# A change to a kernel

A Trainium2 kernel in raw Bass. Each change is traced through the code before it is run; then its result is given, and at the end why.

## The inputs

From the reference program:

~~~python
kernel_name = 'mk_adaln_d1_jaxref_r8_800b0b'
~~~

The reference program's inputs, by name, type and shape:

~~~text
L0_attn_hidden: float32 [4, 1024, 128]
L0_attn_norm1_w: float32 [128]
L0_attn_norm2_w: float32 [128]
L0_attn_g_wq: float32 [128, 128]
L0_attn_g_kv_down: float32 [128, 32]
L0_attn_g_k_up: float32 [32, 32]
L0_attn_g_v_up: float32 [32, 32]
L0_attn_g_wo: float32 [128, 128]
L0_attn_l_wq: float32 [128, 128]
L0_attn_l_wk: float32 [128, 32]
L0_attn_l_wv: float32 [128, 32]
L0_attn_l_wo: float32 [128, 128]
L0_ffn_wqkv: float32 [2, 128, 1536]
L0_ffn_q_scale: float32 [2, 64]
L0_ffn_k_scale: float32 [2, 64]
L0_ffn_wo: float32 [2, 512, 128]
L0_ffn_ln_g: float32 [2, 128]
L0_ffn_ln_b: float32 [2, 128]
L0_ffn_w1: float32 [2, 128, 682]
L0_ffn_b1: float32 [2, 682]
L0_ffn_w2: float32 [2, 341, 128]
L0_ffn_b2: float32 [2, 128]
L0_c: float32 [4, 128]
L0_wmod: float32 [128, 768]
~~~

## The kernel

This version passes the check below. Parts that the changes do not touch are left out, as marked.

~~~python
from contextlib import ExitStack
import numpy as np
import concourse.bass as bass
from concourse import mybir
F32 = mybir.dt.float32
F32R = mybir.dt.float32r
BF16 = mybir.dt.bfloat16
ALU = mybir.AluOpType
ACT = mybir.ActivationFunctionType
AX = mybir.AxisListType.X
P = 128
B, S, D = 4, 1024, 128
TILES = S // P
BANK = 512
HEADS, KV_HEADS, HEAD_DIM = 16, 4, 8
GROUP = HEADS // KV_HEADS
PAIRS = HEAD_DIM // 2
QK_HEADS = HEADS + KV_HEADS
QK_COLS = HEAD_DIM * QK_HEADS
V_COLS = KV_HEADS * HEAD_DIM
QKV_COLS = QK_COLS + V_COLS
LATENT = 32
PAIR = 2
WINDOW_A = 32
SPAN_A = P + WINDOW_A
PARTS = 4
V_PAD = 32
ROPE_BASES = (1e6, 1e4)
ATT_EPS = 1e-6
LN_EPS = 1e-5
DEPTH, FH, FD = 2, 8, 64
INNER = FH * FD
WIN = 64
SPAN_F = P + WIN
HID = 341
HID_BLOCKS = [(0, 128), (128, 128), (256, 85)]
QK_SCALE = 8.0
F_EPS = 1e-5
VF_STRIDE = FD + 1
VF_MOVE = 96
VF_COLS = (FH - 1) * VF_STRIDE + VF_MOVE
ROOTS_AND_EXP = "natural_log_exp_and_others"
class Chain:
    def __init__(self, engine, steps):
        self.engine, self.steps, self.counts = engine, steps, {}
        self.last = steps
    def did(self, instruction, signal=None):
        self.last = self.steps if signal is None else signal
        self.counts[self.last] = self.counts.get(self.last, 0) + 1
        instruction.then_inc(self.last, 1)
    def settle(self):
        self.engine.wait_ge(self.last, self.counts[self.last])
class Scope:
    def __init__(self, nc, prefix):
        self.nc, self.prefix, self.stack, self.sems = nc, prefix, ExitStack(), []
    def __enter__(self):
        self.stack.__enter__()
        return self
    def __exit__(self, *exc):
        return self.stack.__exit__(*exc)
    def sb(self, name, shape, dtype=F32):
        return self.stack.enter_context(self.nc.sbuf_tensor(f"{self.prefix}_{name}", shape, dtype))
    def sem(self, name):
        s = self.stack.enter_context(self.nc.semaphore(f"{self.prefix}_{name}"))
        self.sems.append(s)
        return s
    def clear_semaphores(self):
        with self.nc.Block() as block:
            @block.sync
            def _(sp):
                for s in self.sems:
                    sp.sem_clear(s)
def flat(t):
    return t.rearrange("p a b -> p (a b)")
def widen(ap, shape):
    return ap.to_broadcast(shape)
def newton_step(engine, chain, out, tmp, root, x, signal):
    chain.did(engine.tensor_tensor(tmp, root, root, ALU.mult))
    chain.settle()
    chain.did(engine.tensor_tensor(tmp, tmp, x, ALU.mult))
    chain.settle()
    chain.did(engine.tensor_scalar(tmp, tmp, -0.5, 1.5, ALU.mult, ALU.add))
    chain.settle()
    chain.did(engine.tensor_tensor(out, root, tmp, ALU.mult), signal)
def prepare(nc, psum, dram, keep, att):
    with Scope(nc, "prep") as k:
        loaded, dve_steps, act_steps = k.sem("loaded"), k.sem("dve_steps"), k.sem("act_steps")
        folded_in_psum, sig_ready, table_ready = k.sem("folded"), k.sem("sig"), k.sem("table")
        kv_up = k.sb("kv_up", [LATENT, 2 * V_COLS])
        kv_down_t = k.sb("kv_down_t", [LATENT, D])
        cond = k.sb("cond", [D, B])
        sig = k.sb("sig", [D, B])
        loads = [
            (keep.ident[:], dram["identity"]), (keep.eps[:], dram["eps"]), (keep.part[:], dram["part"]),
            (keep.wmod[:], dram["wmod"]),
            (keep.w_qkv[0][:, 0:QK_COLS].rearrange("p (d h) -> p d h", h=QK_HEADS)[:, :, 0:HEADS],
             dram["g_wq"]),
            (keep.w_qkv[1][:], dram["l_wqkv"]),
            (keep.w_o[0][:], dram["g_wo"]), (keep.w_o[1][:], dram["l_wo"]),
            (keep.norm_w[:], dram["norm_w"]),
            (keep.rope_a[:], dram["rope_a"]), (keep.local_mask[:], dram["local_mask"]),
            (keep.causal_mask[:], dram["causal_mask"]),
            (kv_up[:], dram["kv_up"]), (kv_down_t[:], dram["kv_down_t"]), (cond[:], dram["cond"]),
        ]
        with nc.Block() as block:
            @block.sync
            def _(sp):
                for dst, src in loads:
                    sp.dma_start(dst, src).then_inc(loaded, 16)
            @block.tensor
            def _(pe):
                pe.wait_ge(loaded, 16 * len(loads))
                nc.tensor.matmul(psum[:, 0:2 * V_COLS], kv_down_t[:], kv_up[:],
                                 start=True, stop=True).then_inc(folded_in_psum, 1)
            @block.scalar
            def _(act):
                act.wait_ge(loaded, 16 * len(loads))
                act.activation(sig[:], cond[:], ACT.Exp, scale=-1.0).then_inc(sig_ready, 1)
            @block.vector
            def _(dve):
                c = Chain(dve, dve_steps)
                dve.wait_ge(loaded, 16 * len(loads))
                c.did(nc.vector.tensor_copy(keep.ident_bf[:], keep.ident[:]))
                dve.wait_ge(sig_ready, 1)
                c.did(nc.vector.tensor_scalar_add(sig[:], sig[:], 1.0))
                c.settle()
                c.did(nc.vector.reciprocal(sig[:], sig[:]))
                c.settle()
                c.did(nc.vector.tensor_tensor(keep.silu[:], cond[:], sig[:], ALU.mult))
                dve.wait_ge(folded_in_psum, 1)
                k_cols = keep.w_qkv[0][:, 0:QK_COLS].rearrange("p (d h) -> p d h", h=QK_HEADS)
                c.did(nc.vector.tensor_copy(k_cols[:, :, HEADS:QK_HEADS],
                                            psum[:, 0:V_COLS].rearrange("p (d h) -> p d h", h=KV_HEADS)))
                c.did(nc.vector.tensor_copy(keep.w_qkv[0][:, QK_COLS:QKV_COLS], psum[:, V_COLS:2 * V_COLS]))
            @block.gpsimd
            def _(pool):
                pool.memset(keep.xs[:, :, 0:1], 0.0)
                pool.memset(keep.xs[:, :, S:S + 2], 0.0)
                v5 = att.v[:].rearrange("p e t (g c) -> p e t g c", g=KV_HEADS)
                pool.memset(v5[:, :, :, :, HEAD_DIM:HEAD_DIM + 1], 1.0)
                pool.memset(v5[:, :, :, :, HEAD_DIM + 1:], 0.0)
                pool.memset(att.k_stack[:].bitcast(F32), 0.0)
        k.clear_semaphores()
def attention_pair(nc, psum, dram, keep, k, pair):
    sb, sem = k.sb, k.sem
    h, nrm = (sb(n, [P, PAIR, TILES, D]) for n in ("h", "nrm"))
    ht = sb("ht", [P, PAIR, S])
# ... lines 148 to 159 left out
    E_BUFS = 4
# ... lines 161 to 166 left out
    o_rec = sb("o_rec", [P, TILES // 2, GROUP])
    x_loaded = sem("x_loaded")
    cond_rep_ready, mod_in_psum, mod_copied = sem("cond_rep_s"), sem("mod_in_psum"), sem("mod_copied")
    row_sq_ready, row_root_ready = sem("row_sq_s"), sem("row_root_s")
    h_ready, sq_ready = sem("h_ready"), sem("sq_ready")
    rows_normed, h1_ready, x1_ready, n1_ready = (sem(n) for n in ("rows_normed", "h1_ready", "x1_ready", "n1_ready"))
    xr_ready, xrt_in_psum, ht_ready = sem("xr_ready"), sem("xrt_in_psum"), sem("ht_ready")
    qkv_in_psum, qk_sq_ready, mean_sq_ready = sem("qkv_in_psum"), sem("qk_sq"), sem("mean_sq_s")
    qk_root_ready, rnorm_ready = sem("qk_root"), sem("rnorm_s")
    qk_copied, v_ready, rot_ready, qkt_in_psum = sem("qk_copied"), sem("v_ready"), sem("rot_ready"), sem("qkt_in_psum")
    hi_ready, lo_ready = sem("hi_ready"), sem("lo_ready")
    gathered = [sem("gathered0"), sem("gathered1")]
    scores_done, exp_done, pv_done = sem("scores"), sem("exp"), sem("pv")
    masked, masked_rest = sem("masked"), sem("masked_rest")
    ot_copied, o_in_psum, o_ready = sem("ot_copied"), sem("o_s"), sem("o_ready")
    onT_in_psum, onT_copied, wo_in_psum = sem("onT"), sem("onT_copied"), sem("wo")
    n_ready, nt_in_psum = sem("n_ready"), sem("nt")
    act_steps, dve_steps, pool_steps = sem("act_steps"), sem("dve_steps"), sem("pool_steps")
    x = keep.xres[:].rearrange("p (q e) t d -> p q e t d", e=PAIR)[:, pair]
    state = keep.xs[:].rearrange("p (q e) s -> p q e s", e=PAIR)[:, pair]
    gate_b = keep.gate_b[:].rearrange("p (q e) d -> p q e d", e=PAIR)[:, pair]
    v4 = v[:].rearrange("p e t (g c) -> p e t g c", g=KV_HEADS)
    ps2 = lambda bank: psum[:, bank * BANK:(bank + 2) * BANK]
    qkv_tiles = psum[:, 2 * BANK:6 * BANK].rearrange("p (t c) -> p t c", t=TILES)
    qk_ps = qkv_tiles[:, :, 0:QK_COLS]
    XR_BANK, QT_BANK, KT_BANK, ON_BANK, WO_BANK = (0, 6), (0, 2), (6, 4), (0, 4), (2, 6)
    CHUNK = BANK
    GLOBAL_ORDER = ([0, 3, 2, 1], [0, 7, 6, 5, 4, 3, 2, 1])
    def closes_bank(a, kt, cc):
        return kt == (GLOBAL_ORDER[cc][-1] if a == 0 else 4 * cc + 3)
# ... lines 197 to 209 left out
    UNITS = [units(0), units(1)]
    STEPS = [2, 1]
# ... lines 212 to 216 left out
    def is_masked(a, unit):
        return a == 1 or unit[3] == unit[2] * P
# ... lines 219 to 221 left out
    def opens_bank(a, kt, ch, cc):
        return (kt == 0 and ch == cc) if a == 0 or cc == 0 else kt == 3
    DVE_HEADS = 3
    def mask_window(engine, n, h0, h1):
        width = UNITS[1][n][4]
        heads = probs[:, (unit0[1] + n) % E_BUFS, h0:h1, 0:width]
        return engine.tensor_tensor(heads, heads, widen(keep.local_mask[:, 0:1, 0:width], [P, h1 - h0, width]),
                                    ALU.mult)
    row = lambda e, i: widen(mod[:, e, i * D:(i + 1) * D].rearrange("p (o d) -> p o d", o=1), [P, TILES, D])
    def scale_and_shift(engine, c, rows, e, scale_row, shift_row, signal):
        c.did(engine.tensor_tensor(rows[:, e], rows[:, e], row(e, scale_row), ALU.mult))
        c.settle()
        c.did(engine.tensor_tensor(rows[:, e], rows[:, e], row(e, shift_row), ALU.add), signal)
    def add_gated(engine, c, e, signal=None):
        c.did(engine.tensor_tensor(h[:, e], h[:, e], row(e, 2), ALU.mult))
        c.settle()
        c.did(engine.tensor_tensor(x[:, e], x[:, e], h[:, e], ALU.add), signal)
    with nc.Block() as block:
        @block.sync
        def _(sp):
            for e in range(PAIR):
                sp.dma_start(x[:, e], dram["hidden"][pair, e]).then_inc(x_loaded, 16)
            for n in range(2 * n_heads):
                a, e, g = n // n_heads, n % n_heads // KV_HEADS, n % KV_HEADS
                slot = n % 2
                if g == 0:
                    sp.wait_ge(hi_ready, 2 * (PAIR * a + e + 1))
                    sp.wait_ge(lo_ready, 2 * (PAIR * a + e + 1))
                if n >= 2:
                    sp.wait_ge(scores_done, min(n - 1, n_heads) * steps_per_head[0] +
                               max(n - 1 - n_heads, 0) * steps_per_head[1])
                rows = slice(g * P // KV_HEADS, (g + 1) * P // KV_HEADS)
                for part, src in enumerate((q_hi, q_lo, q_hi, q_lo)):
                    sp.dma_start(q_stack[part::PARTS, slot, :].bitcast(F32),
                                 src[rows, e, :].bitcast(F32)).then_inc(gathered[slot], 16)
                for head in range(GROUP):
                    sp.dma_start(k_stack[32 * head:32 * head + 32, slot, head, :].bitcast(F32),
                                 k_parts[rows, e, :].bitcast(F32)).then_inc(gathered[slot], 16)
        PER_GATHER = 16 * (PARTS + GROUP)
        @block.gpsimd
        def _(pool):
            c = Chain(pool, pool_steps)
            pool.wait_ge(rows_normed, 1)
            scale_and_shift(pool, c, h, 1, 1, 0, h1_ready)
            for i in range(2 * PAIR):
                e = i % PAIR
                pool.wait_ge(qk_root_ready, i + 1)
                newton_step(pool, c, rnorm[:, e], refine[:, e], root[:, e], mean_sq[:, e], rnorm_ready)
            for n, (e, g, kt, q0, width, ch) in enumerate(UNITS[1]):
                pool.wait_ge(exp_done, step0[1] + (n + 1) * STEPS[1])
                mask_window(pool, n, DVE_HEADS, GROUP).then_inc(masked_rest, 1)
            pool.wait_ge(h_ready, 1 + 2 * PAIR)
            add_gated(pool, c, 1, x1_ready)
            pool.wait_ge(rows_normed, 2)
            scale_and_shift(pool, c, nrm, 1, 4, 3, n1_ready)
        @block.tensor
        def _(pe):
            T = nc.tensor
# ... lines 280 to 286 left out
            for a in range(2):
                for e in range(PAIR):
                    pe.wait_ge(xr_ready, PAIR * a + e + 1)
                    for t in range(TILES):
                        ins = T.transpose(psum[:, XR_BANK[e] * BANK + t * P:XR_BANK[e] * BANK + (t + 1) * P],
                                          nrm[:, e, t, :], keep.ident[:])
                        if t % 4 == 3:
                            ins.then_inc(xrt_in_psum, 1)
# ... lines 295 to 303 left out
                for e in range(PAIR):
# ... lines 305 to 308 left out
                    for t in range(TILES):
                        T.transpose(psum[:, q0 + t * P:q0 + (t + 1) * P], rot2[:, e, t, 0:P], keep.ident[:])
                    for t in range(TILES):
                        ins = T.transpose(psum[:, k0 + t * P:k0 + (t + 1) * P], k_rep[:, e, t, :], keep.ident[:])
# ... lines 313 to 315 left out
                def back_transpose(i):
                    pe.wait_ge(ot_copied, i + 1)
                    if i >= 2:
                        pe.wait_ge(o_ready, i - 1)
                    cc = i % 2
                    for t in range(4):
                        ins = T.transpose(psum[:, (6 + cc) * BANK + t * P:(6 + cc) * BANK + (t + 1) * P],
                                          o_t[:, cc * BANK + t * P:cc * BANK + (t + 1) * P], keep.ident[:])
                    ins.then_inc(o_in_psum, 1)
# ... lines 325 to 350 left out
                LAG = 3
# ... lines 352 to 403 left out
        def _(act):
# ... lines 405 to 407 left out
            for e in range(PAIR):
                act.activation(cond_rep[:, e], widen(silu[:, e:e + 1], [P, P]), ACT.Copy).then_inc(cond_rep_ready, 1)
            def inverse_root(out, in_, signal):
                c.did(act.activation(out, in_, ACT.Ln))
                c.settle()
                c.did(act.activation(out, out, ACT.Exp, scale=-0.5), signal)
            def row_roots(turn):
                for e in range(PAIR):
                    act.wait_ge(row_sq_ready, PAIR * turn + e + 1)
                    inverse_root(row_root[:, e], row_sq[:, e], row_root_ready)
# ... lines 418 to 482 left out
        def _(dve):
            c = Chain(dve, dve_steps)
            V = nc.vector
            def refine_root(e):
                newton_step(dve, c, rstd[:, e], row_refine[:, e], row_root[:, e], row_sq[:, e], None)
                c.settle()
            def row_statistics(e):
                for t in range(TILES):
                    c.did(V.bn_stats(stats[:, e, t, :], x[:, e, t, :]))
                c.settle()
                for t in range(TILES):
                    c.did(V.bn_aggr(mv[:, e, t, :], stats[:, e, t, :]))
                c.settle()
                c.did(V.tensor_scalar(row_sq[:, e], mv[:, e, :, 1], LN_EPS, None, ALU.add), row_sq_ready)
            def layernorms(dst, turn, scale_row, shift_row, signal):
                for e in (1, 0):
                    dve.wait_ge(row_root_ready, PAIR * (turn + 1))
                    refine_root(e)
                    for t in range(TILES):
                        c.did(V.tensor_scalar(dst[:, e, t, :], x[:, e, t, :], mv[:, e, t, 0:1], rstd[:, e, t:t + 1],
                                              ALU.subtract, ALU.mult), rows_normed if e == 1 and t == TILES - 1 else None)
                c.settle()
                scale_and_shift(V, c, dst, 0, scale_row, shift_row, signal)
# ... lines 506 to 581 left out
                def copy_chunk(i, n):
                    ch = i % 2
                    dve.wait_ge(pv_done, unit0[a] + n + 1)
                    if i >= 2:
                        dve.wait_ge(o_in_psum, i - 1)
                    c.did(V.tensor_copy(o_t[:, ch * BANK:(ch + 1) * BANK],
                                        psum[:, (4 + ch) * BANK:(5 + ch) * BANK]), ot_copied)
                def normalise(i):
                    e, r = divmod(i - a * n_chunks, n_chunks // PAIR)
                    g, cc = r // 2, r % 2
                    dve.wait_ge(o_in_psum, i + 1)
                    src = psum[:, (6 + cc) * BANK:(7 + cc) * BANK].rearrange("p (t h c) -> p t h c", t=4, h=GROUP)
                    c.settle()
                    c.did(V.reciprocal(o_rec[:], src[:, :, :, HEAD_DIM]))
                    c.settle()
                    dst = o[:, e, 4 * cc:4 * cc + 4, g * GROUP * HEAD_DIM:(g + 1) * GROUP * HEAD_DIM]
                    c.did(V.tensor_tensor(dst.rearrange("p t (h d) -> p t h d", h=GROUP), src[:, :, :, 0:HEAD_DIM],
                                          widen(o_rec[:].rearrange("p t (h o) -> p t h o", o=1),
                                                [P, 4, GROUP, HEAD_DIM]), ALU.mult), o_ready)
# ... lines 601 to 632 left out
            c.settle()
    k.clear_semaphores()
def attention_half(nc, psum, dram, keep):
    with Scope(nc, "att") as k:
        k.k_stack = k.sb("k_stack", [P, 2, GROUP, S], F32R)
        k.v = k.sb("v", [P, PAIR, TILES, KV_HEADS * V_PAD])
        prepare(nc, psum, dram, keep, k)
        with nc.Fori(0, B // PAIR) as pair:
            attention_pair(nc, psum, dram, keep, k, pair)
class Kept:
    pass
def keep_tensors(nc, stack):
    keep = Kept()
    sb = lambda n, shape, dt=F32: stack.enter_context(nc.sbuf_tensor(n, shape, dt))
    keep.ident, keep.ident_bf = sb("ident", [P, P]), sb("ident_bf", [P, P], BF16)
    keep.eps = sb("epsilons", [P, 2])
    keep.part = sb("part", [P, 2])
    keep.wmod = sb("wmod", [P, 6 * D])
    keep.w_qkv = [sb(f"w_qkv{a}", [P, QKV_COLS]) for a in range(2)]
    keep.w_o = [sb(f"w_o{a}", [P, D]) for a in range(2)]
    keep.norm_w = sb("norm_w", [P, 2])
    keep.rope_a = sb("rope_a", [P, 2, 2, TILES, HEAD_DIM])
    keep.local_mask, keep.causal_mask = sb("local_mask", [P, 1, SPAN_A]), sb("causal_mask", [P, 1, P])
    keep.silu = sb("silu", [D, B])
    keep.gate_b = sb("gate_b", [P, B, D])
    keep.xres = sb("xres", [P, B, TILES, D])
    keep.xs = sb("xs", [P, B, S + 2])
    return keep
def load_layer(nc, dram, k, layer):
# ... lines 662 to 670 left out
    loaded, tables = k.layer_loaded, k.tables_done
    k_pairs = k.k_t[:].rearrange("p (i j) t -> p i j t", j=2)
    with nc.Block() as block:
        @block.sync
        def _(sp):
            for dst, src in loads:
                sp.dma_start(dst, src).then_inc(loaded, 16)
        @block.gpsimd
        def _(pool):
            pool.memset(k.max_t[:], 0.0)
            pool.memset(k.v[:, :, 0:FH * VF_STRIDE].rearrange("p t (h c) -> p t h c", h=FH)[:, :, :, FD:FD + 1], 1.0)
            pool.memset(k.v[:, :, FH * VF_STRIDE:], 0.0)
        @block.vector
        def _(dve):
            nc.vector.memset(k_pairs[FD:P, :, 0, :], 0.0)
            nc.vector.memset(k_pairs[0:FD, :, 1, :], 0.0)
            dve.wait_ge(loaded, 16 * len(loads))
            nc.vector.tensor_copy(k.band_bf[:], band)
            nc.vector.tensor_copy(flat(k.pick[:]), pick)
            h = FD // 2
            base_sin, sin = (tab[:].rearrange("p t (i d) -> p t i d", i=2) for tab in (k.base_sin, k.sin))
            scale = k.qk_scale[:].rearrange("p (o i d) -> p o i d", o=1, i=2)
            nc.vector.tensor_tensor(k.cos[:], k.base_cos[:],
                                    widen(k.qk_scale[:].rearrange("p (o d) -> p o d", o=1), [P, TILES, 2 * FD]),
                                    ALU.mult).then_inc(tables, 1)
            for lo in (0, h):
                other = h - lo
                nc.vector.tensor_tensor(sin[:, :, :, lo:lo + h], base_sin[:, :, :, lo:lo + h],
                                        widen(scale[:, :, :, other:other + h], [P, TILES, 2, h]),
                                        ALU.mult).then_inc(tables, 1)
    with nc.Block() as block:
        @block.sync
        def _(sp):
            sp.sem_clear(loaded)
            sp.sem_clear(tables)
FFN_SIGNALS = {
# ... lines 707 to 715 left out
STEP_SIGNALS = ["act_steps", "dve_steps", "pool_steps"]
DVE_NORM = 10
def scale_heads(engine, chain, k, t, h0, h1, signal):
    r = k.rot[:, t % 2, h0 * FD:h1 * FD].rearrange("p (h d) -> p h d", d=FD)
    rn = k.rnorm[:, t % 2, h0:h1].rearrange("p (h o) -> p h o", o=1)
    chain.did(engine.tensor_tensor(r, r, widen(rn, [P, h1 - h0, FD]), ALU.mult), signal)
def ffn_pair(nc, psum, keep, k, pair):
    state = keep.xs[:].rearrange("p (q e) s -> p q e s", e=PAIR)[:, pair]
    signals_before = [{name: e * FFN_SIGNALS[name] for name in FFN_SIGNALS} for e in range(PAIR)]
    g = k.signals
    bank = lambda i, n=1: psum[:, i * BANK:(i + n) * BANK]
    HN_BANK, Y_BANK = (3, 6), (4, 5)
    slot = BANK // 2
    def score_cols(t):
        return (WIN if t == 0 else 0), SPAN_F
    def st_width(kt):
        return min(SPAN_F, S - kt * P)
    with nc.Block() as block:
        @block.tensor
        def _(pe):
            T = nc.tensor
# ... lines 737 to 755 left out
                def qk_transposes(t):
                    pe.wait_ge(g["qk_rotated"], before["qk_rotated"] + t + 1)
                    pe.wait_ge(g["k_rotated"], before["k_rotated"] + t + 1)
                    if t >= 1:
                        pe.wait_ge(g["qkt_copied"], before["qkt_copied"] + t)
                    elif e == 1:
                        pe.wait_ge(g["hn_ready"], before["hn_ready"])
                        pe.wait_ge(g["xn_ready"], before["xn_ready"])
                    for i in range(8):
                        ins = T.transpose(psum[:, 6 * BANK + i * P:6 * BANK + (i + 1) * P],
                                          k.rot[:, t % 2, i * P:(i + 1) * P], keep.ident[:])
                    ins.then_inc(g["qkt_in_psum"], 1)
# ... lines 768 to 789 left out
                def max_transpose(t):
                    pe.wait_ge(g["neg_ready"], before["neg_ready"] + t + 1)
                    if t >= 2:
                        pe.wait_ge(g["mt_copied"], before["mt_copied"] + t - 1)
                    T.transpose(bank(4 + t % 2).bitcast(BF16)[0:FH, 0:P], k.neg_max[:, t, :],
                                keep.ident_bf[:]).then_inc(g["mt_in_psum"], 1)
# ... lines 796 to 803 left out
                def key_scores(kt, hf):
                    w = st_width(kt)
                    pe.wait_ge(g["mt_copied"], before["mt_copied"] + min(kt + 2, TILES))
                    if kt >= 1:
                        pe.wait_ge(g["masked"], before["masked"] + 2 * kt + hf - 1)
                    for i in range(4):
                        head = 4 * hf + i
                        out = psum[:, 2 * hf * BANK + i * slot:2 * hf * BANK + i * slot + w]
                        T.matmul(out, k.k_t[:, head, kt * P:(kt + 1) * P], k.q_t[:, head // 2, kt * P:kt * P + w],
                                 start=True, stop=False)
                        ins = T.matmul(out, k.pick[:, head, :], k.max_t[:, kt * P:kt * P + w], start=False, stop=True)
                    ins.then_inc(g["st_in_psum"], 1)
# ... lines 816 to 831 left out
                def out_transposes(t):
                    pe.wait_ge(g["o_normed"], before["o_normed"] + 2 * t + 2)
                    if t >= 1:
                        pe.wait_ge(g["ot_copied"], before["ot_copied"] + t)
                    for i in range(4):
                        ins = T.transpose(psum[:, 6 * BANK + i * P:6 * BANK + (i + 1) * P],
                                          k.o[:, t % 2, i * P:(i + 1) * P], keep.ident[:])
                    ins.then_inc(g["ot_in_psum"], 1)
                def project_out(c):
                    pe.wait_ge(g["ot_copied"], before["ot_copied"] + 4 * c + 4)
                    if c >= 1:
                        pe.wait_ge(g["resid_done"], before["resid_done"] + c)
                        pe.wait_ge(g["xn_ready"], before["xn_ready"] + c)
                    for i in range(4):
                        ins = T.matmul(bank(7), k.w_o[:, i, :], k.o_t[:, i, :], start=i == 0, stop=i == 3)
                    ins.then_inc(g["wo_in_psum"], 1)
                def x_transposes(c):
                    pe.wait_ge(g["resid_done"], before["resid_done"] + c + 1)
                    for i in range(4):
                        t = 4 * c + i
                        ins = T.transpose(psum[:, 7 * BANK + i * P:7 * BANK + (i + 1) * P],
                                          k.xw[:, e, t * P:(t + 1) * P], keep.ident[:])
                    ins.then_inc(g["xt_in_psum"], 1)
                def xn_transposes(c):
                    pe.wait_ge(g["xn_ready"], before["xn_ready"] + c + 1)
                    if c == 0:
                        pe.wait_ge(g["masked"], before["masked"] + 2 * TILES)
                    else:
                        pe.wait_ge(g["ot_copied"], before["ot_copied"] + TILES)
                    for i in range(4):
                        ins = T.transpose(psum[:, HN_BANK[c] * BANK + i * P:HN_BANK[c] * BANK + (i + 1) * P],
                                          k.xn[:, 4 * c + i, :], keep.ident[:])
                    ins.then_inc(g["hn_in_psum"], 1)
                def up(n):
                    c, j = divmod(n, 3)
                    pe.wait_ge(g["hn_ready"], before["hn_ready"] + c + 1)
                    if n >= 2:
                        pe.wait_ge(g["u_ready"], before["u_ready"] + n - 1)
                    r0, rows = HID_BLOCKS[j]
                    for i in range(2):
                        ins = T.matmul(psum[0:rows, (2 * (n % 2) + i) * BANK:(2 * (n % 2) + i + 1) * BANK],
                                       k.w1[:, i * HID + r0:i * HID + r0 + rows],
                                       k.hn[:, c * BANK:(c + 1) * BANK], start=True, stop=True)
                    ins.then_inc(g["ag_in_psum"], 1)
                def down(c):
                    pe.wait_ge(g["u_ready"], before["u_ready"] + 3 * c + 3)
                    for j, (r0, rows) in enumerate(HID_BLOCKS):
                        ins = T.matmul(bank(Y_BANK[c]), k.w2[0:rows, j, :], k.u[0:rows, c, j, :],
                                       start=j == 0, stop=j == 2)
                    ins.then_inc(g["y_in_psum"], 1)
# ... lines 882 to 908 left out
        def _(act):
            c = Chain(act, g["act_steps"])
            for e, before in enumerate(signals_before):
# ... lines 912 to 928 left out
                def copy_qkt(t):
                    act.wait_ge(g["qkt_in_psum"], before["qkt_in_psum"] + t + 1)
                    cols = slice(t * P, (t + 1) * P)
                    c.did(act.activation(k.q_t[:, :, cols], bank(6).rearrange("p (i t) -> p i t", i=4), ACT.Copy))
                    for j, half in ((0, slice(0, FD)), (1, slice(FD, P))):
                        dst = k.k_t[half, :, cols].rearrange("p (i j) t -> p i j t", j=2)[:, :, j, :]
                        c.did(act.activation(dst, psum[half, 7 * BANK:8 * BANK].rearrange("p (i t) -> p i t", i=4),
                                             ACT.Copy), g["qkt_copied"] if j else None)
# ... lines 937 to 945 left out
                def row_roots(i):
                    act.wait_ge(g["mv_ready"], before["mv_ready"] + i + 1)
                    r = k.rstd[:, 4 * i:4 * i + 4, :]
                    c.did(act.activation(r, k.mv[:, 4 * i:4 * i + 4, 1:2], ACT.Ln, bias=keep.eps[:, 0:1]))
                    c.settle()
                    c.did(act.activation(r, r, ACT.Exp, scale=-0.5), g["rstd_ready"])
                def hn_copy(i):
                    act.wait_ge(g["hn_in_psum"], before["hn_in_psum"] + i + 1)
                    c.did(act.activation(k.hn[:, i * BANK:(i + 1) * BANK], bank(HN_BANK[i]), ACT.Identity,
                                         scale=k.vec[:, 0:1], bias=k.vec[:, 1:2]), g["hn_ready"])
                for kt in range(TILES + 2):
# ... lines 957 to 962 left out
                    if kt >= 2:
# ... lines 964 to 967 left out
                        c.did(act.activation(k.o_t[:, :, (t % 4) * P:(t % 4 + 1) * P],
                                             bank(6).rearrange("p (i t) -> p i t", i=4), ACT.Copy), g["ot_copied"])
                    if kt == 8:
                        row_roots(0)
                def gelu(n):
                    j = n % 3
                    rows = HID_BLOCKS[j][1]
                    act.wait_ge(g["ag_in_psum"], before["ag_in_psum"] + n + 1)
                    if n >= 2:
                        act.wait_ge(g["u_ready"], before["u_ready"] + n - 1)
                    c.did(act.activation(k.gelu[0:rows, n % 2, :],
                                         psum[0:rows, (1 + 2 * (n % 2)) * BANK:(2 + 2 * (n % 2)) * BANK],
                                         ACT.Gelu, bias=k.b1[0:rows, 3 + j:4 + j]), g["gelu_ready"])
# ... lines 981 to 989 left out
                gelu(5)
        @block.gpsimd
        def _(pool):
            c = Chain(pool, g["pool_steps"])
            for e, before in enumerate(signals_before):
                for t in range(TILES):
                    pool.wait_ge(g["roped"], before["roped"] + t + 1)
                    c.did(pool.tensor_tensor(k.rot[:, t % 2, :], k.rot[:, t % 2, :], k.rot_sin[:, t % 2, :], ALU.add),
                          g["added"])
                    pool.wait_ge(g["root_ready"], before["root_ready"] + t + 1)
                    if t >= 2:
                        pool.wait_ge(g["qk_rotated"], before["qk_rotated"] + t - 1)
                    newton_step(pool, c, k.rnorm[:, t % 2, :], k.refine[:, t % 2, :], k.root[:, t % 2, :],
                                k.ssq[:, t % 2, :], g["rn_ready"])
                    c.settle()
                    scale_heads(pool, c, k, t, DVE_NORM, 2 * FH, g["k_rotated"])
        @block.vector
        def _(dve):
            c = Chain(dve, g["dve_steps"])
            V = nc.vector
            for e, before in enumerate(signals_before):
                if e == 0:
                    c.did(V.tensor_copy(k.xw[:, 0, 0:S + 1], state[:, 0, 0:S + 1]), g["xw_ready"])
                def rope(t):
                    dve.wait_ge(g["sq_ready"], before["sq_ready"] + t + 1)
                    if t >= 2:
                        dve.wait_ge(g["rn_ready"], before["rn_ready"] + t - 1)
                    c.did(V.tensor_reduce(k.ssq[:, t % 2, :], k.sq[:].rearrange("p (h d) -> p h d", d=FD), AX, ALU.add))
                    c.settle()
                    c.did(V.tensor_scalar(k.ssq[:, t % 2, :], k.ssq[:, t % 2, :], 1e-24, None, ALU.max), g["ssq_ready"])
                    if t >= 2:
                        dve.wait_ge(g["qkt_in_psum"], before["qkt_in_psum"] + t - 1)
                    src = bank(2 * (t % 2), 2).rearrange("p (i h d) -> p i h d", i=2, h=FH)
                    heads = lambda tab: tab.rearrange("p (i o d) -> p i o d", i=2, o=1)
                    as_heads = lambda ap: ap.rearrange("p (i h d) -> p i h d", i=2, h=FH)
                    c.did(V.tensor_tensor(as_heads(k.rot[:, t % 2, :]), src,
                                          widen(heads(k.cos[:, t, :]), [P, 2, FH, FD]), ALU.mult))
                    for lo in (0, FD // 2):
                        other = FD // 2 - lo
                        c.did(V.tensor_tensor(as_heads(k.rot_sin[:, t % 2, :])[:, :, :, lo:lo + FD // 2],
                                              src[:, :, :, other:other + FD // 2],
                                              widen(heads(k.sin[:, t, :])[:, :, :, lo:lo + FD // 2],
                                                    [P, 2, FH, FD // 2]), ALU.mult), g["roped"] if lo else None)
                def normalise(t):
                    dve.wait_ge(g["added"], before["added"] + t + 1)
                    dve.wait_ge(g["rn_ready"], before["rn_ready"] + t + 1)
                    scale_heads(V, c, k, t, 0, DVE_NORM, g["qk_rotated"])
                def row_maxima(t):
                    lo, hi = score_cols(t)
                    for hf in range(2):
                        dve.wait_ge(g["s_in_psum"], before["s_in_psum"] + 2 * t + hf + 1)
                        src = bank(2 * hf, 2).rearrange("p (h c) -> p h c", h=4)
                        c.did(V.tensor_reduce(k.row_max[:, t, 4 * hf:4 * hf + 4], src[:, :, lo:hi], AX, ALU.max),
                              g["maxed"])
                    c.settle()
                    c.did(V.tensor_scalar(k.neg_max[:, t, :], k.row_max[:, t, :], -1.0, None, ALU.mult), g["neg_ready"])
# ... lines 1046 to 1053 left out
                def norm_out(t):
                    for hf in range(2):
                        dve.wait_ge(g["o_in_psum"], before["o_in_psum"] + 2 * t + hf + 1)
                        src = psum[:, (4 + hf) * BANK:(4 + hf) * BANK + 4 * VF_STRIDE].rearrange(
                            "p (h c) -> p h c", h=4)
                        rec = k.o_rec[:, 4 * hf:4 * hf + 4]
                        if t >= 1:
                            c.settle()
                        c.did(V.reciprocal(rec, src[:, :, FD]))
                        c.settle()
                        if t >= 2 and hf == 0:
                            dve.wait_ge(g["ot_in_psum"], before["ot_in_psum"] + t - 1)
                        dst = k.o[:, t % 2, hf * 4 * FD:(hf + 1) * 4 * FD].rearrange("p (h d) -> p h d", h=4)
                        c.did(V.tensor_tensor(dst, src[:, :, 0:FD],
                                              widen(rec.rearrange("p (h o) -> p h o", o=1), [P, 4, FD]), ALU.mult),
                              g["o_normed"])
                def add_residual(n):
                    dve.wait_ge(g["wo_in_psum"], before["wo_in_psum"] + n + 1)
                    for half, shift in ((slice(0, 64), 0), (slice(64, P), 1)):
                        x = k.xw[half, e, n * BANK + shift:(n + 1) * BANK + shift]
                        c.did(V.tensor_tensor(x, x, psum[half, 7 * BANK:8 * BANK], ALU.add),
                              g["resid_done"] if shift else None)
                def row_stats(i):
                    dve.wait_ge(g["xt_in_psum"], before["xt_in_psum"] + i + 1)
                    for t in range(4):
                        c.did(V.bn_stats(k.stats[:, 4 * i + t, :], psum[:, 7 * BANK + t * P:7 * BANK + (t + 1) * P]))
                    c.settle()
                    for t in range(4):
                        c.did(V.bn_aggr(k.mv[:, 4 * i + t, :], k.stats[:, 4 * i + t, :]), g["mv_ready"] if t == 3 else None)
                def normalise_rows(i):
                    dve.wait_ge(g["rstd_ready"], before["rstd_ready"] + i + 1)
                    for t in range(4):
                        n = 4 * i + t
                        c.did(V.tensor_scalar(k.xn[:, n, :], psum[:, 7 * BANK + t * P:7 * BANK + (t + 1) * P],
                                              k.mv[:, n, 0:1], k.rstd[:, n, :],
                                              ALU.subtract, ALU.mult), g["xn_ready"] if t == 3 else None)
                def gate(n):
                    i, j = divmod(n, 3)
                    rows = HID_BLOCKS[j][1]
                    dve.wait_ge(g["gelu_ready"], before["gelu_ready"] + n + 1)
                    a = psum[0:rows, 2 * (n % 2) * BANK:(2 * (n % 2) + 1) * BANK]
                    c.did(V.scalar_tensor_tensor(k.u[0:rows, i, j, :], a, k.b1[0:rows, j:j + 1],
                                                 k.gelu[0:rows, n % 2, :], ALU.add, ALU.mult), g["u_ready"])
                def finish(n):
                    dve.wait_ge(g["y_in_psum"], before["y_in_psum"] + n + 1)
                    for half, shift in ((slice(0, 64), 0), (slice(64, P), 1)):
                        cols = slice(n * BANK + shift, (n + 1) * BANK + shift)
                        c.did(V.scalar_tensor_tensor(state[half, e, cols], psum[half, Y_BANK[n] * BANK:(Y_BANK[n] + 1) * BANK],
                                                     k.vec[half, 2:3], k.xw[half, e, cols], ALU.add, ALU.add),
                              g["y_added"] if shift else None)
                def mask_scores(kt):
                    w = st_width(kt)
                    for hf in range(2):
                        dve.wait_ge(g["st_in_psum"], before["st_in_psum"] + 2 * kt + hf + 1)
                        if kt >= 3:
                            dve.wait_ge(g["o_in_psum"], before["o_in_psum"] + 2 * (kt - 1))
                        src = bank(2 * hf, 2).rearrange("p (h c) -> p h c", h=4)
                        c.did(V.tensor_tensor(k.probs[:, kt % 3, 4 * hf:4 * hf + 4, 0:w], src[:, :, 0:w],
                                              widen(k.band_t[:, 0:1, 0:w], [P, 4, w]), ALU.add), g["masked"])
                mask_scores(0)
                if e == 0:
                    c.did(V.tensor_copy(k.xw[:, 1, 0:S + 1], state[:, 1, 0:S + 1]), g["xw_ready"])
                for t in range(TILES - 1):
                    mask_scores(t + 1)
# ... lines 1118 to 1125 left out
                gate(1)
                normalise_rows(1)
                gate(2)
                gate(3)
                finish(0)
                gate(4)
                gate(5)
                finish(1)
                c.settle()
    k.clear_semaphores()
def ffn_half(nc, psum, dram, keep):
    with Scope(nc, "ffn") as k:
        sb = k.sb
        k.w_qkv, k.w_o = sb("w_qkv", [P, 3 * INNER]), sb("w_o", [P, INNER // P, D])
        k.w1, k.w2 = sb("w1", [P, 2 * HID]), sb("w2", [P, 3, D])
        k.vec, k.b1, k.qk_scale = sb("vec", [P, 3]), sb("b1", [P, 6]), sb("qk_scale", [P, 2 * FD])
        k.base_cos, k.base_sin, k.cos, k.sin = (sb(n, [P, TILES, 2 * FD])
                                                for n in ("base_cos", "base_sin", "cos", "sin"))
        k.xw = sb("xw", [P, PAIR, S + 2])
        k.rot, k.rot_sin = sb("rot", [P, 2, 2 * INNER]), sb("rot_sin", [P, 2, 2 * INNER])
        k.sq = sb("sq", [P, 2 * INNER])
        k.ssq, k.root, k.rnorm, k.refine = (sb(n, [P, 2, 2 * FH]) for n in ("ssq", "root", "rnorm", "refine"))
        k.q_t, k.k_t = sb("q_t", [P, FH // 2, S]), sb("k_t", [P, FH, S])
        k.q_t_bf = k.q_t[:].bitcast(BF16).rearrange("p i (t w) -> p i t w", w=2)
        k.k_t_bf = k.k_t[:].bitcast(BF16).rearrange("p i (t w) -> p i t w", w=2)
        k.v = sb("v", [P, TILES, VF_COLS])
        k.band_bf, k.band_t = sb("band", [P, SPAN_F], BF16), sb("band_t", [P, 1, SPAN_F])
        k.pick = sb("pick", [P, FH, P], BF16)
        k.row_max, k.neg_max = sb("row_max", [P, TILES, FH]), sb("neg_max", [P, TILES, FH], BF16)
        k.max_t = sb("max_t", [P, S], BF16)
        k.probs = sb("probs", [P, 3, FH, SPAN_F])
        k.o, k.o_rec, k.o_t = sb("o", [P, 2, INNER]), sb("o_rec", [P, FH]), sb("o_t", [P, INNER // P, BANK])
        k.stats, k.mv, k.rstd = sb("stats", [P, TILES, 6]), sb("mv", [P, TILES, 2]), sb("rstd", [P, TILES, 1])
        k.xn = k.sq[:].rearrange("p (t d) -> p t d", t=TILES)
        k.hn = k.rot_sin[:, 0, :]
        k.gelu = k.rot_sin[:, 1, :].rearrange("p (i c) -> p i c", i=2)
        k.u = flat(k.q_t[:])[:, 0:6 * BANK].rearrange("p (c j t) -> p c j t", c=2, j=3)
        k.layer_loaded, k.tables_done = k.sem("layer_loaded"), k.sem("tables_done")
        k.signals = {n: k.sem(n) for n in [*FFN_SIGNALS, *STEP_SIGNALS]}
        with nc.Fori(0, DEPTH) as layer:
            load_layer(nc, dram, k, layer)
            with nc.Fori(0, B // PAIR) as pair:
                ffn_pair(nc, psum, keep, k, pair)
def write_out(nc, psum, dram, keep):
    with Scope(nc, "out") as k:
        state, y = k.sb("state", [P, S]), k.sb("y", [P, TILES, D])
        state_ready, t_in_psum, y_ready, stored = (k.sem(n) for n in ("state", "t_in_psum", "y_ready", "stored"))
        gated = k.sem("gated")
        with nc.Fori(0, B) as b:
            with nc.Block() as block:
                @block.scalar
                def _(act):
                    for half, shift in ((slice(0, 64), 0), (slice(64, P), 1)):
                        act.activation(state[half, :], keep.xs[half, b, shift:shift + S],
                                       ACT.Copy).then_inc(state_ready, 1)
                @block.tensor
                def _(pe):
                    pe.wait_ge(state_ready, 2)
                    for t in range(TILES):
                        ins = nc.tensor.transpose(psum[:, t * P:(t + 1) * P], state[:, t * P:(t + 1) * P],
                                                  keep.ident[:])
                    ins.then_inc(t_in_psum, 1)
                @block.vector
                def _(dve):
                    dve.wait_ge(t_in_psum, 1)
                    nc.vector.tensor_tensor(
                        y[:], psum[:, 0:2 * BANK].rearrange("p (t d) -> p t d", t=TILES),
                        widen(keep.gate_b[:, b, :].rearrange("p (o d) -> p o d", o=1), [P, TILES, D]),
                        ALU.mult).then_inc(gated, 1)
                    dve.wait_ge(gated, 1)
                    nc.vector.tensor_tensor(y[:], y[:], keep.xres[:, b, :, :], ALU.add).then_inc(y_ready, 1)
                @block.sync
                def _(sp):
                    sp.wait_ge(y_ready, 1)
                    sp.dma_start(dram["out"][b].rearrange("(t p) d -> p t d", p=P), y[:]).then_inc(stored, 16)
                    sp.wait_ge(stored, 16)
            k.clear_semaphores()
def build_program(nc, dram):
    with ExitStack() as stack:
        psum = stack.enter_context(nc.psum_tensor("psum", [P, 8 * BANK], F32))
        keep = keep_tensors(nc, stack)
        attention_half(nc, psum, dram, keep)
        ffn_half(nc, psum, dram, keep)
        write_out(nc, psum, dram, keep)
def head_columns(w, heads):
    return w.reshape(D, heads, PAIRS, 2).transpose(0, 3, 2, 1).reshape(D, HEAD_DIM, heads)
def constants():
    f = np.float32
    pos = np.arange(S, dtype=f)
    rope_a = np.zeros((2, 2, S, HEAD_DIM), f)
    for a, base in enumerate(ROPE_BASES):
        inv = f(1) / np.power(f(base), np.arange(0, HEAD_DIM, 2, dtype=f) / f(HEAD_DIM))
        ang = (pos[:, None] * inv[None, :]).astype(f)
        cos, sin = np.cos(ang), np.sin(ang)
        rope_a[a, 0] = np.concatenate([cos, cos], 1)
        rope_a[a, 1] = np.concatenate([-sin, sin], 1)
    rope_a = rope_a.reshape(2, 2, TILES, P, HEAD_DIM).transpose(3, 0, 1, 2, 4)
    key, query = np.arange(P)[:, None], np.arange(SPAN_A)[None, :]
    local = ((query >= key) & (query - key < WINDOW_A)).astype(f)
    causal = (query[:, :P] >= key).astype(f)
    half = np.arange(0, FD, 2, dtype=f)
    ang = (pos[:, None] * (f(1) / np.power(f(10000), half / f(FD)))[None, :]).astype(f)
    base = (half + f(0.4 * FD)) / f(1.4 * FD)
    xpos = np.power(base[None, :], ((pos - S // 2) / f(WIN // 2))[:, None]).astype(f)
    cos, sin = np.cos(ang), np.sin(ang)
    both = lambda q, k_: np.concatenate([q, k_], 1).reshape(TILES, P, 2 * FD).transpose(1, 0, 2)
    twice = lambda lo, hi: np.concatenate([lo, hi], 1)
    f_cos = both(twice(cos * xpos, cos * xpos), twice(cos / xpos, cos / xpos))
    f_sin = both(twice(-sin * xpos, sin * xpos), twice(-sin / xpos, sin / xpos))
    q_pos, k_pos = np.arange(P)[:, None] + WIN, np.arange(SPAN_F)[None, :]
    seen = (k_pos <= q_pos) & (k_pos >= q_pos - WIN)
    k_pos, q_pos = np.arange(P)[:, None], np.arange(SPAN_F)[None, :]
    seen_t = (k_pos <= q_pos) & (k_pos >= q_pos - WIN)
    pick = np.zeros((P, FH, P), f)
    for head in range(FH):
        pick[head, head, :] = 1
    lower = np.arange(P) // 2 % 2
    return {
        "part": np.stack([1 - 2 * lower, lower], 1).astype(f),
        "f_cos": f_cos, "f_sin": f_sin, "f_band": np.where(seen, f(0), f(-1e30)),
        "f_band_t": np.where(seen_t, f(0), f(-1e30)),
        "f_pick": pick.reshape(P, FH * P),
        "identity": np.eye(P, dtype=f), "rope_a": rope_a, "local_mask": local[:, None, :],
        "causal_mask": causal[:, None, :],
        "eps": np.tile(np.array([[LN_EPS, 10 * np.log(2.0)]], f), (P, 1)),
# ... lines 1251 to 1279 left out
def kernel(**inputs):
    import concourse.bacc as bacc
    from concourse.bass_utils import run_bass_kernel_spmd
    nc = bacc.Bacc("TRN2", target_bir_lowering=False, num_devices=1)
    arrays, dram = {}, {}
    for name, value in {**layouts(inputs), **constants()}.items():
        value = np.ascontiguousarray(value)
        arrays[f"in_{name}"] = value
        dram[name] = nc.dram_tensor(f"in_{name}", value.shape, F32, kind="ExternalInput").ap()
    dram["out"] = nc.dram_tensor("out", (B, S, D), F32, kind="ExternalOutput").ap()
# ... lines 1290 to 1293 left out
~~~

## The check

Each version is built for the chip and then run in the instruction-level simulator with its race detector on. The run must end, and the outputs must be finite and agree with the reference within bounds. A version can fail by a data race, a semaphore race, a deadlock, NaN or inf, wrong values, a read of memory that it has not written, or a refusal by the build. The simulator fills memory that was never written with NaN and refuses most reads of bytes that still belong to an earlier tile.

## Change 1, to the kernel above

~~~diff
--- before.py
+++ after.py
@@ -84,8 +84,8 @@
     chain.did(engine.tensor_tensor(out, root, tmp, ALU.mult), signal)
 def prepare(nc, psum, dram, keep, att):
     with Scope(nc, "prep") as k:
-        loaded, dve_steps, act_steps = k.sem("loaded"), k.sem("dve_steps"), k.sem("act_steps")
-        folded_in_psum, sig_ready, table_ready = k.sem("folded"), k.sem("sig"), k.sem("table")
+        loaded, dve_steps = k.sem("loaded"), k.sem("dve_steps")
+        folded_in_psum, sig_ready = k.sem("folded"), k.sem("sig")
         kv_up = k.sb("kv_up", [LATENT, 2 * V_COLS])
         kv_down_t = k.sb("kv_down_t", [LATENT, D])
         cond = k.sb("cond", [D, B])
@@ -1168,38 +1168,39 @@
                 ffn_pair(nc, psum, keep, k, pair)
 def write_out(nc, psum, dram, keep):
     with Scope(nc, "out") as k:
-        state, y = k.sb("state", [P, S]), k.sb("y", [P, TILES, D])
-        state_ready, t_in_psum, y_ready, stored = (k.sem(n) for n in ("state", "t_in_psum", "y_ready", "stored"))
-        gated = k.sem("gated")
-        with nc.Fori(0, B) as b:
-            with nc.Block() as block:
-                @block.scalar
-                def _(act):
-                    for half, shift in ((slice(0, 64), 0), (slice(64, P), 1)):
-                        act.activation(state[half, :], keep.xs[half, b, shift:shift + S],
-                                       ACT.Copy).then_inc(state_ready, 1)
-                @block.tensor
-                def _(pe):
-                    pe.wait_ge(state_ready, 2)
-                    for t in range(TILES):
-                        ins = nc.tensor.transpose(psum[:, t * P:(t + 1) * P], state[:, t * P:(t + 1) * P],
-                                                  keep.ident[:])
+        y = k.sb("y", [P, B, TILES, D])
+        t_in_psum, gated, y_ready, stored = (k.sem(n) for n in ("t_in_psum", "gated", "y_ready", "stored"))
+        with nc.Block() as block:
+            @block.tensor
+            def _(pe):
+                for b in range(B):
+                    for i in range(2):
+                        half = slice(64 * i, 64 * (i + 1))
+                        for t in range(TILES):
+                            c0 = (2 * b + i) * BANK + t * 64
+                            ins = nc.tensor.transpose(psum[:, c0:c0 + 64],
+                                                      keep.xs[half, b, i + t * P:i + (t + 1) * P],
+                                                      keep.ident[half, half])
                     ins.then_inc(t_in_psum, 1)
-                @block.vector
-                def _(dve):
-                    dve.wait_ge(t_in_psum, 1)
-                    nc.vector.tensor_tensor(
-                        y[:], psum[:, 0:2 * BANK].rearrange("p (t d) -> p t d", t=TILES),
-                        widen(keep.gate_b[:, b, :].rearrange("p (o d) -> p o d", o=1), [P, TILES, D]),
-                        ALU.mult).then_inc(gated, 1)
-                    dve.wait_ge(gated, 1)
-                    nc.vector.tensor_tensor(y[:], y[:], keep.xres[:, b, :, :], ALU.add).then_inc(y_ready, 1)
-                @block.sync
-                def _(sp):
-                    sp.wait_ge(y_ready, 1)
-                    sp.dma_start(dram["out"][b].rearrange("(t p) d -> p t d", p=P), y[:]).then_inc(stored, 16)
-                    sp.wait_ge(stored, 16)
-            k.clear_semaphores()
+            @block.vector
+            def _(dve):
+                for b in range(B):
+                    dve.wait_ge(t_in_psum, b + 1)
+                    for i in range(2):
+                        half = slice(64 * i, 64 * (i + 1))
+                        src = psum[:, (2 * b + i) * BANK:(2 * b + i + 1) * BANK]
+                        nc.vector.tensor_tensor(
+                            y[:, b, :, half], src.rearrange("p (t d) -> p t d", t=TILES),
+                            widen(keep.gate_b[:, b, half].rearrange("p (o d) -> p o d", o=1), [P, TILES, 64]),
+                            ALU.mult).then_inc(gated, 1)
+                    dve.wait_ge(gated, 2 * (b + 1))
+                    nc.vector.tensor_tensor(y[:, b], y[:, b], keep.xres[:, b, :, :], ALU.add).then_inc(y_ready, 1)
+            @block.sync
+            def _(sp):
+                for b in range(B):
+                    sp.wait_ge(y_ready, b + 1)
+                    sp.dma_start(dram["out"][b].rearrange("(t p) d -> p t d", p=P), y[:, b]).then_inc(stored, 16)
+                sp.wait_ge(stored, 16 * B)
 def build_program(nc, dram):
     with ExitStack() as stack:
         psum = stack.enter_context(nc.psum_tensor("psum", [P, 8 * BANK], F32))
~~~

### Trace

1. Hunks in order.
   - `prepare`: the semaphores `act_steps` and `table_ready` are no longer created.
   - `write_out` buffers: `state` goes, and `y` grows to `[P, B, TILES, D]`. Semaphores are now `t_in_psum`, `gated`, `y_ready` and `stored`.
   - `write_out` control: the `Fori` over `b`, the scalar block and `k.clear_semaphores()` go. One Block with Python loops replaces them.
   - Tensor block: 64-partition transposes read straight from `keep.xs`, with `keep.ident[half, half]`, into banks 2b and 2b+1.
   - Vector block: two gated multiplies and one residual add per `b`.
   - Sync block: four stores, then one wait on `stored`.

2. Does any line of `prepare` still use the two removed names? Its body is printed whole. The tensor block increments `folded_in_psum`, scalar `sig_ready`, vector uses `Chain(dve, dve_steps)`, and sync uses `loaded`. Gpsimd signals nothing. The `act_steps` of `attention_pair` is that function's own `sem("act_steps")`. Neither removed name is waited on or incremented, and `clear_semaphores` walks only `self.sems`. The removal is inert.

3. Transpose shapes. For i = 0, `keep.xs[0:64, b, t*P:(t+1)*P]` is [64, 128], the identity is [64, 64] at partitions 0 to 63, and the output is [128, 64]. With out = in.T @ identity the contraction is 64, M = 128 and N = 64, so all three agree. For i = 1 both operands start at partition 64, and `keep.ident[64:128, 64:128]` is a diagonal block of the full identity, hence a 64x64 identity. The Trainium skill's TensorE page takes the row tile from the SBUF start partition, legal at 0/32/64/96; both operands sit at 64, and the output starts at PSUM partition 0. All three tensors are F32, and the odd column start for i = 1 is still a multiple of 4 bytes. The operands are legal.

4. Are the right source columns read? The old copies used shift 0 for channels 0 to 63 and shift 1 for channels 64 to 127. The new slice is `i + t*P : i + (t+1)*P`: t=0 gives 0:128 or 1:129, t=3 gives 384:512 or 385:513, t=7 gives 896:1024 or 897:1025. The width is S+2 = 1026, so the end is inside. `finish(1)` writes upper-half columns 513 to 1024 and `finish(0)` 1 to 512, so column 1024 is written. Lower-half columns 0 to 1023 are covered as well. Values match the old `state`.

5. PSUM placement: `c0 = (2 * b + i) * BANK + t * 64`.
   - b=0, i=0: 0, 64, ..., 448, ending at 512.
   - b=0, i=1: 512 to 1023.
   - b=2, i=0: 2048 to 2559.
   - b=3, i=1, t=7: 3584+448 = 4032, ending at 4096, the exact end of `psum`.

   No transpose crosses a bank, and no bank is reused.

6. Could two row tiles hit one bank together? Half 0 uses row tile 0 and half 1 row tile 64, and such transposes may overlap in the array. The PSUM page warns that different row tiles writing one bank × quadrant collide. Here row tile 0 writes banks 0, 2, 4, 6 and row tile 64 writes 1, 3, 5, 7. At the i change, bank 0's t=7 may overlap bank 1's t=0; at the b change, bank 1 meets bank 2. They are always different banks, so the split by `2 * b + i` removes this collision. Eight transposes sharing a bank do not accumulate, and clearing written-bits does not clear neighbouring data.

7. What does `t_in_psum` cover? The retained `ins.then_inc(t_in_psum, 1)` sits at the indentation of `for i`, inside `for b`. It therefore fires once per `b`, on i=1, t=7. Do the half-0 transposes precede its completion? The TensorE page states that matmuls start and end in program order, across tiles too, and that one increment on the last is sound. Values are 1, 2, 3, 4; vector waits `b + 1`. At b=0 vector reads banks 0 and 1 while TensorE may be writing 2 to 7. At b=3 it waits for 4 and reads 6 and 7. No bank has two users at once.

8. First reads of `keep.xs` on TensorE. Who wrote those bytes? The vector block of `ffn_pair` writes them and ends in `c.settle()`, after `finish(1)` signalled `y_added`. That settle covers the last write, and the earlier writes belong to the same strict-FIFO engine. Then the block closes, `k.clear_semaphores()` runs in its own Block, and the loops end. The `write_out` transposes stand in a later Block. The removed wait `pe.wait_ge(state_ready, 2)` guarded only `state`, which no longer exists, so nothing it protected remains. The old PSUM readers in `finish` are covered by the same settle.

9. Vector arithmetic. `src` is 512 columns viewed as t=8, d=64. `gate_b[:, b, half]` is [P, 64], then [P, 1, 64], widened to [P, 8, 64]. The output `y[:, b, :, half]` is [P, 8, 64]. Column d of the transpose is channel 64i+d, the same channel as the `gate_b` slice and the `y` slice. Only one input is PSUM. Two multiplies fill all 128 channels, so the add reads no unwritten element.

10. Is the same-engine read-after-write closed? The VectorE page says its DRAIN does not make it safe. `gated` rises twice per `b`: the waits are 2 at b=0, 4 at b=1 and 8 at b=3. Vector issues nothing for b+1 before passing the wait for b, so later increments cannot fill it. The in-place add has identical input and output addresses, and both SBUF inputs start at partition 0, so no quadrant mismatch arises.

11. Stores. Sync waits `y_ready` at b+1, raised by the add itself. While a store reads `y[:, b]`, vector writes `y[:, b+1]`, other bytes, so dropping the per-iteration `stored` wait exposes no overwrite. The DMA page warns about several transfers in flight on one semaphore, but only for intermediate thresholds. The sole wait is `16 * B` = 64, which needs all four. The DRAM rearrange matches [P, 8, 128].

12. Semaphore start and end. The new waits need zero at entry. The earlier scopes clear theirs with `clear_semaphores`, and `layer_loaded` and `tables_done` are in `k.sems` too. With no `Fori` left, no wait on these four runs a second time. `out` semaphores stay nonzero at the end, yet no printed line waits on them after `stored` reaches 64; the kernel's last lines are left out and are not guessed at.

13. Space: `y` is 4·8·128·4 = 16 KiB against the former 8 KiB for `state` plus `y`, at a point where the large `ffn` scope has been released. That leaves ample room.

14. Weighing: no fault was found. The riskiest new access is the pair of 64-row transposes at different row tiles, closed by `c0 = (2 * b + i) * BANK + t * 64` giving each tile its own bank. A smaller doubt is builder treatment of an identity starting at partition 64, where shapes and start partitions agree. The forecast is that the check passes.

Verdict before the run: it passes the check (chance of passing: 92 in 100).

### Result

The version passed the check.

## Why change 1 passed

A near version failed with a data race:

~~~text
PsumBankConflict: PSUM bank conflict (core 0): PE WRITE(psum) and the earlier PE WRITE(psum) both use PSUM bank 0, partitions 0-31, and nothing orders them: the earlier instruction is PE instruction #7674 and engine PE is only synchronized with PE instructions through #7673. PSUM collision: two Tensor Engine matmuls from different row tiles (stationary operands at SBUF partitions 0 and 64, tiling mode 64x128) write the same PSUM bank quadrant (partitions 0-127 and 0-127) without ordering. The PE array runs different row tiles of one tiling mode concurrently; on trn2 this is NRT error 1004 (PSUM_COLLISION) at 4 or more fp32 columns per matmul and silently wrong sums at 1-2 columns.
[cut]
~~~

From that version to this one:

~~~diff
--- before.py
+++ after.py
@@ -1175,10 +1175,11 @@
             def _(pe):
                 for b in range(B):
-                    for t in range(TILES):
-                        for half, shift in ((slice(0, 64), 0), (slice(64, P), 1)):
-                            c0 = 2 * b * BANK + t * P
-                            ins = nc.tensor.transpose(
-                                psum[:, c0 + half.start:c0 + half.stop],
-                                keep.xs[half, b, shift + t * P:shift + (t + 1) * P], keep.ident[half, half])
+                    for i in range(2):
+                        half = slice(64 * i, 64 * (i + 1))
+                        for t in range(TILES):
+                            c0 = (2 * b + i) * BANK + t * 64
+                            ins = nc.tensor.transpose(psum[:, c0:c0 + 64],
+                                                      keep.xs[half, b, i + t * P:i + (t + 1) * P],
+                                                      keep.ident[half, half])
                     ins.then_inc(t_in_psum, 1)
             @block.vector
@@ -1186,9 +1187,12 @@
                 for b in range(B):
                     dve.wait_ge(t_in_psum, b + 1)
-                    nc.vector.tensor_tensor(
-                        y[:, b], psum[:, 2 * b * BANK:2 * (b + 1) * BANK].rearrange("p (t d) -> p t d", t=TILES),
-                        widen(keep.gate_b[:, b, :].rearrange("p (o d) -> p o d", o=1), [P, TILES, D]),
-                        ALU.mult).then_inc(gated, 1)
-                    dve.wait_ge(gated, b + 1)
+                    for i in range(2):
+                        half = slice(64 * i, 64 * (i + 1))
+                        src = psum[:, (2 * b + i) * BANK:(2 * b + i + 1) * BANK]
+                        nc.vector.tensor_tensor(
+                            y[:, b, :, half], src.rearrange("p (t d) -> p t d", t=TILES),
+                            widen(keep.gate_b[:, b, half].rearrange("p (o d) -> p o d", o=1), [P, TILES, 64]),
+                            ALU.mult).then_inc(gated, 1)
+                    dve.wait_ge(gated, 2 * (b + 1))
                     nc.vector.tensor_tensor(y[:, b], y[:, b], keep.xres[:, b, :, :], ALU.add).then_inc(y_ready, 1)
             @block.sync
~~~

The place most likely to break is the pair of 64-row transposes. `keep.xs[half, b, ...]` and `keep.ident[half, half]` start at partition 0 for i = 0 and at partition 64 for i = 1, so they are different row tiles, and TensorE may run them concurrently. The deciding rule is in the PSUM skill page and in the message: different row tiles of one tiling mode must not write one bank and quadrant unordered. `c0 = (2 * b + i) * BANK + t * 64` keeps them apart: row tile 0 writes banks 0, 2, 4, 6 and row tile 64 writes 1, 3, 5, 7.

The near version used `c0 = 2 * b * BANK + t * P` and wrote `c0 + half.start:c0 + half.stop`, alternating halves inside the `t` loop. At b = 0, t = 0 the two transposes write columns 0 to 63 and 64 to 127, both in bank 0. The message names that case: bank 0, stationary operands at partitions 0 and 64, neither ordered. Disjoint columns do not help, since the conflict is per bank and quadrant. The read side follows the new layout: `src` takes one bank per half, and `dve.wait_ge(gated, 2 * (b + 1))` counts both multiplies before the add.

The trace in hindsight. The forecast was right. Step 6 decided it: it asked whether two row tiles could share a bank and closed the question with the bank formula, which is the very fault of the near version. Step 5 supplied the column ranges, ending at 4096, and they recount correctly. Step 12 rested in part on the kernel's left-out last lines, and said so. The result settles step 14's doubt about an identity starting at partition 64, as far as build and simulator go; a chip run is not run.

To carry over. When a change splits TensorE transposes or matmuls by operand start partition, list the PSUM banks each row tile writes: unordered writes from two row tiles of one tiling mode must not share a bank and quadrant, and disjoint columns of one bank are not enough.
